# A change to a kernel

A Trainium2 kernel in raw Bass. Each change is traced through the code before it is run; then its result is given, and at the end why.

## The inputs

From the reference program:

~~~python
kernel_name = 'mk_recurrent_d4_jaxref_r8_c0a422'
~~~

The reference program's inputs, by name, type and shape:

~~~text
L0_attn_hidden_states: float32 [2, 1024, 128]
L0_attn_w_q: float32 [32, 128]
L0_attn_w_k: float32 [32, 128]
L0_attn_w_v: float32 [32, 128]
L0_attn_w_o: float32 [128, 32]
L0_attn_gate: float32 [1]
L0_attn_memory: float32 [32, 32]
L0_attn_memory_norm: float32 [32]
L0_ffn_cond: float32 [4, 512, 64]
L0_ffn_mask: float32 [4, 512]
L0_ffn_W_shared: float32 [128, 128]
L0_ffn_W_expert: float32 [128, 128]
L0_ffn_W_gate: float32 [128, 7]
L0_ffn_bias: float32 [128]
L1_attn_W_in: float32 [128, 512]
L1_attn_b_in: float32 [512]
L1_attn_W_xp: float32 [256, 64]
L1_attn_b_xp: float32 [64]
L1_attn_W_dt: float32 [256, 128]
L1_attn_b_dt: float32 [128]
L1_attn_W_out: float32 [256, 128]
L1_attn_b_out: float32 [128]
L1_attn_A_log: float32 [64]
L1_attn_D: float32 [128]
L1_ffn_norm_weight: float32 [128]
L1_ffn_router_w: float32 [8, 128]
L1_ffn_sw1: float32 [128, 512]
L1_ffn_sb1: float32 [512]
L1_ffn_sw2: float32 [512, 128]
L1_ffn_sb2: float32 [128]
L1_ffn_ew1: float32 [8, 128, 512]
L1_ffn_eb1: float32 [8, 512]
L1_ffn_ew2: float32 [8, 512, 128]
L1_ffn_eb2: float32 [8, 128]
L2_attn_w_G: float32 [8, 4, 128]
L2_attn_b_G: float32 [8, 4]
L2_attn_w_K: float32 [8, 64, 128]
L2_attn_w_V: float32 [8, 64, 128]
L2_attn_w_Q: float32 [8, 64, 128]
L2_attn_w_O: float32 [512, 128]
L2_attn_init_K_rec: float32 [4, 32, 64]
L2_attn_init_V_rec: float32 [4, 32, 64]
L2_ffn_W_r: float32 [128, 128]
L2_ffn_W_k: float32 [128, 128]
L2_ffn_W_v: float32 [128, 128]
L2_ffn_mu_r: float32 [128]
L2_ffn_mu_k: float32 [128]
L3_attn_w_qkv: float32 [192, 128]
L3_attn_w_out: float32 [128, 64]
L3_attn_b_out: float32 [128]
L3_ffn_router_w: float32 [16, 128]
L3_ffn_router_bias: float32 [16]
L3_ffn_up_proj: float32 [16, 128, 64]
L3_ffn_gate_proj: float32 [16, 128, 64]
L3_ffn_down_proj: float32 [16, 64, 128]
L3_ffn_sh_gate: float32 [128, 128]
L3_ffn_sh_up: float32 [128, 128]
L3_ffn_sh_down: float32 [128, 128]
~~~

## The kernel

This version passes the check below. Parts that the changes do not touch are left out, as marked.

~~~python
from contextlib import ExitStack
from itertools import zip_longest
import numpy as np
import concourse.bass as bass
from concourse import mybir
ALU = mybir.AluOpType
ACT = mybir.ActivationFunctionType
AX = mybir.AxisListType
F32 = mybir.dt.float32
BF16 = mybir.dt.bfloat16
U32 = mybir.dt.uint32
B, T, D = 2, 1024, 128
P = 128
GT = 512
G = T // GT
CT = 128
# ... lines 17 to 22 stand in the diff
E1, H1 = 8, 512
HJ = H1 // P
NH, NE, L, DK = 8, 4, 32, 64
NB = T // L
GB = GT // L
# ... lines 28 to 65 left out
    at, out = 0, {}
# ... lines 67 to 70 left out
class Steps:
    def __init__(self, sem, reached):
        self.sem, self.count, self.reached = sem, 0, reached
    def step(self, *milestone, by=1):
        self.count += by
        if milestone:
            self.reached[milestone] = (self.sem.name, self.count)
        return self.sem, by
def four_layers(nc, known, x_in, cf, cb, p0, s0, p1, b1, s1, eb2, ew1, ew2, p2, bg, p3, wout3, out):
    reached = {}
    with ExitStack() as ctx:
# ... lines 82 to 84 left out
        def sem(name):
            sems[name] = ctx.enter_context(nc.semaphore(name))
            return sems[name]
        def at(*milestone):
            name, value = known.get(milestone, ("next_x", 16))
            return sems[name], value
        def packed(tile, pack):
            where, _ = columns(pack)
# ... lines 93 to 105 left out
        W0, S0, S1 = packed(w0t, PACK0), packed(w0s, SMALL0), packed(w1s, SMALL1)
        W1 = packed(w1t, PACK1) | packed(w1b, BIAS1)
# ... lines 108 to 110 left out
        K, KB = packed(const, CONST), packed(constb, CONSTB)
        ident = K["ident"]
        center = K["center"]
        mean = K["mean"]
        ones = K["ones"][0:ST]
# ... lines 116 to 126 left out
        half1 = sb("half1", [P, 5])
# ... lines 128 to 133 left out
        xn = [xn_a[:, 1:T + 1], xn_b[:, :], xn_a[:, 1:T + 1], xn_b[:, :]]
        sq = sb("sq", [P, 2, GT])
        rs = sb("rs", [P, 2, GT])
# ... lines 137 to 153 left out
        xi = take([2, T])
        sr = take([2, GT])
        hx = take([2, GT])
        tx = take([2, GT])
        dab = take([GT])
        dpos = take([GT])
        decay = take([T], ST)
        bx = take([T], ST)
# ... lines 162 to 167 stand in the diff
        pr = take([2 * C, E1])
        top1 = take([2 * C, 8])
        idx1 = take([2 * C, 8], dt=U32)
        idf1 = take([2 * C, 8])
        wsm1 = take([2 * C, 4])
        oh1 = take([2, 2 * C, E1])
        cmb1 = take([2 * C, E1])
        cbt1 = take([2, GT], E1)
# ... lines 176 to 208 left out
        xr = take([GT])
# ... lines 210 to 252 left out
        ready = {n: sem(f"loaded_{n}") for n in ("first", "one", "experts", "two", "three")}
# ... lines 254 to 256 left out
        prog = {(e, l): Steps(sem(f"l{l}_{e}"), reached) for l in range(4)
                for e in ("tensor", "vector", "scalar", "gpsimd")}
        def gs(g):
            return slice(g * GT, (g + 1) * GT)
        def cs(c):
            return slice(c * CT, (c + 1) * CT)
        with nc.Block() as block:
            @block.sync
            def _(sp):
# ... lines 266 to 276 left out
            def _(pool):
# ... lines 278 to 281 left out
                pool.wait_ge(once.sem, once.count)
            @block.vector
            def _(dve):
                dve.wait_ge(ready["first"], 16 * 7)
                v = once_v
                def done():
                    dve.wait_ge(v.sem, v.count)
                nc.vector.tensor_scalar(half0[:], W0["bias"], 0.5, None, ALU.mult).then_inc(*v.step())
                nc.vector.tensor_scalar(half1[:, 0:4], W1["bin"], 0.5, None, ALU.mult).then_inc(*v.step())
                nc.vector.tensor_scalar(half1[:, 4:5], W1["sb2"], 0.5, None, ALU.mult).then_inc(*v.step())
                nc.vector.tensor_scalar(neg_bg[:], w_bg[:], -1.0, None, ALU.mult).then_inc(*v.step())
                nc.vector.tensor_reduce(flag[:, 2:3], W0["mnorm"], AX.X, ALU.add).then_inc(*v.step())
                done()
                nc.vector.tensor_scalar(flag[:, 2:3], flag[:, 2:3], EPS_MEM, None, ALU.is_ge).then_inc(*v.step())
                dve.wait_ge(once_a.sem, 1)
                nc.vector.tensor_scalar(flag[:, 3:4], flag[:, 3:4], 1.0, None, ALU.add).then_inc(*v.step())
# ... lines 298 to 301 left out
                nc.vector.tensor_scalar(flag[:, 0:1], flag[:, 3:4], -1.0, 1.0, ALU.mult, ALU.add).then_inc(*v.step())
                dve.wait_ge(once_a.sem, 2)
                nc.vector.tensor_scalar(neg_a[:], neg_a[:], -1.0, None, ALU.mult).then_inc(*v.step())
            @block.scalar
            def _(act):
                act.wait_ge(ready["first"], 16 * 7)
                nc.scalar.activation(flag[:, 3:4], W0["gate"], ACT.Exp, scale=-1.0).then_inc(*once_a.step())
                nc.scalar.activation(neg_a[:], S1["alog"], ACT.Exp).then_inc(*once_a.step())
        with nc.Fori(0, B) as b:
            with nc.Block(no_gpsimd_drain=True) as block:
# ... lines 312 to 315 left out
                def _(sp):
# ... lines 317 to 320 left out
                    for g in range(G):
                        sp.wait_ge(*at("x out", g))
                        sp.dma_start(ov[bass.ds(b * P, P), gs(g)], x[:, gs(g)]).then_inc(stores, 16)
# ... lines 324 to 326 left out
                def _(pe):
                    now = [0]
                    growing = set()
                    def step(*m):
                        growing.discard(m)
                        return prog["tensor", now[0]].step(*m)
                    def fresh(ring, *job):
                        while True:
                            i = rings[ring][turn[ring] % 4]
                            turn[ring] += 1
                            if owner.get(i) not in growing:
                                break
                        if job[0] in ("ff", "s", "o3"):
                            growing.add(job)
                        if i in owner:
                            pe.wait_ge(*at(*owner[i], "read"))
                        owner[i] = job
                        reached[job + ("bank",)] = i
                        return bank[i]
                    def mm(o, lhsT, rhs, start=True, stop=True):
                        return nc.tensor.matmul(o, lhsT, rhs, start=start, stop=stop, skip_group_check=True)
                    def norm(l, g):
                        if l:
# ... lines 350 to 358 stand in the diff
                    def layer0(g):
                        xg = xn[0][:, gs(g)]
                        pe.wait_ge(*at("xn", 0, g))
                        o = fresh("quick", "qk0", g)
                        mm(o[0:2 * DM], W0["wqk"], xg).then_inc(*step("qk0", g))
                        o = fresh("quick", "kvg0", g)
                        for c in range(C):
                            i = mm(o[:, c * KVG:(c + 1) * KVG], xg[:, cs(c)], W0["wkvg"])
# ... lines 367 to 403 left out
                        yield
                        o = fresh("quick", "ct0", g)
                        pe.wait_ge(*at("ctok", g))
                        for c in range(C):
                            i = nc.tensor.transpose(o[0:DM, cs(c)], ctok[:, g, c], ident[:])
                        i.then_inc(*step("ct0", g))
                        yield
                        o = fresh("slow", "s", 0, g)
                        pe.wait_ge(*at("comb0", g))
# ... lines 413 to 438 stand in the diff
                        def first(e):
                            for j in range(HJ):
                                w = W1["sw1"][:, cs(j)] if e == E1 else w_ew1[:, e, cs(j)]
                                mm(fresh("quick", "h1", g, e, j)[:], w, nm[:, gs(g)]).then_inc(*step("h1", g, e, j))
                        def second(e):
                            h = hid[:, e % 2]
                            if e == E1:
                                pe.wait_ge(*at("hid", g, e, 2))
                                pe.wait_ge(*at("hid", g, e, 3))
                                for j in range(HJ):
                                    i = mm(ff[:], W1["sw2"][:, cs(j)], h[:, j], start=False, stop=False)
                                i.then_inc(*step("eo", g, e))
                                return
                            o = fresh("slow", "eo", g, e)
                            pe.wait_ge(*at("hid", g, e, 2))
                            pe.wait_ge(*at("hid", g, e, 3))
                            for c in range(C):
                                for j in range(HJ):
                                    i = mm(o[:, cs(c)], h[:, j, cs(c)], w_ew2[:, e, j], start=j == 0,
# ... lines 458 to 487 stand in the diff
                            second(e - 1)
                        second(E1)
                        pe.wait_ge(*at("acc", g, E1 - 1))
                        for c in range(C):
                            i = mm(ff[:, cs(c)], acc[:, c], ident[:], start=False, stop=c == C - 1)
                        i.then_inc(*step("ff", 1, g))
                    def gates(g):
                        if g == 0:
                            pe.wait_ge(ready["two"], 32)
                        pe.wait_ge(*at("xn", 2, g))
                        mm(fresh("quick", "gt", g)[0:32], W2["wg"], xn[2][:, gs(g)]).then_inc(*step("gt", g))
                    def layer2_rec(g):
                        xg = xn[2][:, gs(g)]
                        for j in range(4):
                            mm(fresh("quick", "q2", g, j)[:], W2["wq"][:, cs(j)], xg).then_inc(*step("q2", g, j))
                        pe.wait_ge(*at("g3", g))
                        for e in range(NE):
                            mm(fresh("quick", "ga", g, e)[:], sel_e[:, e:e + 1].to_broadcast([96, P]), g3[:]).then_inc(*step("ga", g, e))
                        accs = {}
                        def spread(n):
                            he = n % NH * NE + n // NH
                            mm(fresh("quick", "gb", g, n)[:], sel_he[:, he:he + 1].to_broadcast([96, P]), g3[:]).then_inc(
# ... lines 510 to 597 left out
                    def entry3(g):
                        xg = xn[3][:, gs(g)]
# ... lines 600 to 613 left out
                    def layer3(g):
                        xg = xn[3][:, gs(g)]
# ... lines 616 to 648 left out
                        def first(k):
                            wg_, wu_ = ((W3["shg"], W3["shu"]) if k == EP3 else
                                        (W3["gate"][:, cs(k)], W3["up"][:, cs(k)]))
                            mm(fresh("quick", "gate3", g, k)[:], wg_, xg).then_inc(*step("gate3", g, k))
                            mm(fresh("quick", "up3", g, k)[:], wu_, xg).then_inc(*step("up3", g, k))
# ... lines 654 to 657 left out
                        def second(k):
                            pe.wait_ge(*at("hh3", g, k))
                            w = W3["shd"] if k == EP3 else W3["down"][:, cs(k)]
                            i = mm(ff[:], w, hh3[:, k % 3], start=k == EP3, stop=k == EP3 - 1)
                            i.then_inc(*(step("ff", 3, g) if k == EP3 - 1 else step("dn3", g, k)))
# ... lines 663 to 715 left out
                def psum(*job):
                    return bank[known.get(job + ("bank",), 0)]
                @block.scalar
                def _(act):
                    now = [0]
                    def step(*m):
                        return prog["scalar", now[0]].step(*m)
                    def after(*needs):
                        s = prog["scalar", now[0]]
                        if not s.count and now[0]:
                            s = prog["scalar", now[0] - 1]
                        if s.count:
                            act.wait_ge(s.sem, s.count)
                        for m in needs:
# ... lines 730 to 744 stand in the diff
                    def layer0(g):
                        after(("qk0", g))
                        qk = psum("qk0", g)[0:2 * DM]
                        fn(ek[:, g], qk, ACT.Relu, scale=-1.0).then_inc(*step())
                        after()
                        fn(ek[:, g], ek[:, g], ACT.Exp, scale=-1.0).then_inc(*step("ek", g))
                        yield
                        after(("kvg0", g))
                        kv = psum("kvg0", g)[:, 0:C * KVG].rearrange("p (c k) -> p c k", k=KVG)
                        fn(vtok0[:, g * C:(g + 1) * C, 0:DM], kv[:, :, DM:2 * DM], ACT.Copy).then_inc(
                            *step("vtok0", g))
                        fn(et[:, g], kv[:, :, 0:DM], ACT.Relu, scale=-1.0).then_inc(*step())
                        after()
                        fn(et[:, g], et[:, g], ACT.Exp, scale=-1.0).then_inc(*step("et", g))
                        yield
                        after(("gdiff", g))
                        fn(gw[:, g * C:(g + 1) * C, 1], gw[:, g * C:(g + 1) * C, 0], ACT.Exp).then_inc(
                            *step("gexp", g))
                        yield
                        after(("ff", 0, g))
                        fn(tz0[:, g], psum("ff", 0, g)[:], ACT.Tanh, scale=0.5, bias=half0[:]).then_inc(*step("tz", 0, g))
                        yield
                        after(("ct0", g))
# ... lines 768 to 794 stand in the diff
                                if e >= 2:
                                    needs.append(("eo", g, e - 2))
                                elif g == 1:
                                    needs.append(("eo", 0, E1 - 1 + (1 if e % 2 == 0 else 0)))
                                after(*needs)
                                bias = W1["sb1"][:, j:j + 1] if e == E1 else W1["eb1"][:, e * HJ + j:e * HJ + j + 1]
# ... lines 801 to 820 stand in the diff
                                gates(0)
                        gate(1, g, psum("ff", 1, g)[:], half1[:, 4:5], ("ff", 1, g))
                    def gates(g):
                        after(("gt", g), *([("g3", 0)] if g else []))
                        fn(gfm[:, 0], psum("gt", g)[0:32], ACT.Exp, scale=-1.0, bias=neg_bg[:]).then_inc(
                            *step("gt", g, "read"))
                    def layer2_rec(g):
                        if g == 0:
                            after(("x", 2, 1))
                        for j in range(4):
                            after(("q2", g, j), *([("s2", 0, GB - 1)] if g else []))
                            for half in range(2):
                                fn(qf[:, :, 2 * j + half], psum("q2", g, j)[half * 64:half * 64 + 64].rearrange(
                                    "p (l q) -> p l q", q=L), ACT.Copy, scale=DK ** -0.5).then_inc(*step("qf", g, j))
                            reached[("q2", g, j, "read")] = reached[("qf", g, j)]
                        for e in range(NE):
                            after(("ga", g, e), *([("rec", 0, NE - 1)] if g else []))
                            fn(abc[:, e, :, 1:L + 1],
                               psum("ga", g, e)[:].rearrange("p (l c) -> p l c", c=L), ACT.Relu, scale=-1.0,
                               bias=1.0).then_inc(*step("abc", g, e))
                            reached[("ga", g, e, "read")] = reached[("abc", g, e)]
                        for e in range(NE):
# ... lines 843 to 845 left out
                            fn(rec[:, 1 + g * GB:1 + (g + 1) * GB, 1:L + 1, e],
                               psum("gkv", g, e)[:].rearrange("p (l c) -> p l c", c=L), ACT.Copy).then_inc(
                                *step("gkv_s", g, e))
                            reached[("gkv", g, e, "read")] = reached[("gkv_s", g, e)]
                    def layer2_att(g):
                        for n, blocks in enumerate(VT_JOBS[g]):
                            after(("vt", g, n), *([("pv", 0, GB - 1)] if g else []))
                            k = len(blocks)
                            fn(vt[:, blocks[0]:blocks[0] + k], psum("vt", g, n)[:, 0:k * DK].rearrange(
                                "p (a b) -> p a b", b=DK), ACT.Copy).then_inc(*step("vt_s", g, n))
                            reached[("vt", g, n, "read")] = reached[("vt_s", g, n)]
                        def probs(l):
# ... lines 858 to 863 left out
                            for hg in range(2):
                                fn(prob[:, l % 3, hg], psum("s2", g, l)[:, hg * 256:hg * 256 + 256], ACT.Exp,
                                   bias=smx[:, l % 4, hg:hg + 1],
                                   accum_out=smx[:, l % 4, 2 + hg:3 + hg]).then_inc(*step("e2", g, l))
                            reached[("s2", g, l, "read")] = reached[("e2", g, l)]
                        def turned(l):
# ... lines 870 to 875 left out
                            fn(pt[:, l % 3], psum("pt", g, l)[:], ACT.Copy).then_inc(*step("pt_s", g, l))
                            reached[("pt", g, l, "read")] = reached[("pt_s", g, l)]
                        ahead = entry3(0)
                        for l in range(GB + 3):
                            if l == 2:
                                after(("r2", g))
                                fn(tr[:], psum("r2", g)[:], ACT.Tanh, scale=0.5).then_inc(*step("r2", g, "read"))
# ... lines 883 to 885 left out
                                fn(kr[:], kr[:], ACT.Square).then_inc(*step("kr", g))
                            if l == 6:
                                after(("of", g), *([("x", 3, 0)] if g else []))
                                fn(tz[:], of[:], ACT.Tanh, scale=0.25).then_inc(*step("tz", 2, g))
# ... lines 890 to 911 left out
                    def layer3(g):
                        def probs(c):
# ... lines 914 to 919 left out
                            for k in range(halves):
                                keys = min(GT, (n + 1) * CT - k * GT)
                                fn(p3b[:, n % 2, k * GT:k * GT + keys], psum("s3", n, k)[:, 0:keys], ACT.Exp,
                                   bias=sm3[:, n, 0:1], accum_out=sm3[:, n, 1 + k:2 + k]).then_inc(
                                    *step("e3", n, k))
                                reached[("s3", n, k, "read")] = reached[("e3", n, k)]
                        def turned(c):
                            n = g * C + c
                            halves = (n + 4) // 4
                            for k in range(halves):
                                kc = min(4, n + 1 - 4 * k)
                                after(("pt3", n, k), *([("pv3", n - 1, (n + 3) // 4 - 1)] if n else []))
                                fn(pt3[:, k, 0:kc], psum("pt3", n, k)[:, 0:kc * CT].rearrange(
                                    "p (a b) -> p a b", b=CT), ACT.Copy).then_inc(*step("pt3_s", n, k))
# ... lines 934 to 938 left out
                        for i in range(len(units) + 2):
                            if i < len(units):
# ... lines 941 to 947 left out
                                fn(tg3[:, i % 2], psum("gate3", g, k)[:], ACT.Tanh, scale=0.5).then_inc(
                                    *step("tg3", g, k))
                            if i == 2:
                                after(("ct3", g))
                                fn(ct3[:, g], psum("ct3", g)[0:48].bitcast(BF16)[:, 0:GT], ACT.Copy).then_inc(
# ... lines 953 to 960 left out
                            if i == len(units):
# ... lines 962 to 965 left out
                                fn(o3[:, g], psum("ob3", g)[0:DK], ACT.Copy).then_inc(*step("o3_s", g))
# ... lines 967 to 987 left out
                def _(dve):
                    now = [0]
                    v = nc.vector
                    def step(*m):
                        return prog["vector", now[0]].step(*m)
                    def after(*needs):
                        s = prog["vector", now[0]]
                        if not s.count and now[0]:
                            s = prog["vector", now[0] - 1]
                        if s.count:
                            dve.wait_ge(s.sem, s.count)
# ... lines 999 to 1008 stand in the diff
                            *step(*(("x", l + 1, g) if l < 3 else ("x out", g))))
                    def finish(l, g, gated, scale):
                        after(("s", l, g))
                        v.scalar_tensor_tensor(hz[:], psum("s", l, g)[:], scale, gated, ALU.mult, ALU.mult).then_inc(
                            *step("s", l, g, "read"))
                        add_up(l, g)
                    def merge(l, g, half_s, bias):
                        after(("ff", l, g), ("tz", l, g))
                        v.scalar_tensor_tensor(hz[:], psum("ff", l, g)[:], bias, half_s, ALU.add, ALU.mult).then_inc(
                            *step("ff", l, g, "read"))
                        after()
                        v.scalar_tensor_tensor(hz[:], tz[:], 1.0, hz[:], ALU.add, ALU.mult).then_inc(*step())
                        add_up(l, g)
                    def layer0(g):
# ... lines 1023 to 1026 left out
                        v.scalar_tensor_tensor(sgq[:, gs(g)], qk[0:DM], 0.0, ek[0:DM, g], ALU.max,
                                               ALU.add).then_inc(*step())
                        v.scalar_tensor_tensor(sgk[:, gs(g)], qk[DM:2 * DM], 0.0, ek[DM:2 * DM, g], ALU.max,
                                               ALU.add).then_inc(*step("sgk", g))
# ... lines 1031 to 1034 left out
                        v.scalar_tensor_tensor(ktok[:, cc], kv[:, :, 0:DM], 0.0, et[:, g], ALU.max,
                                               ALU.add).then_inc(*step("ktok0", g))
# ... lines 1037 to 1045 left out
                        v.tensor_scalar(gw[:, cc, 2], gw[:, cc, 1], 1.0, None, ALU.add).then_inc(*step())
# ... lines 1047 to 1051 left out
                        v.tensor_tensor(gw[:, cc, 5], gw[:, cc, 4], gw[:, cc, 3], ALU.add).then_inc(*step())
# ... lines 1053 to 1057 left out
                        for c in range(C):
                            n = g * C + c
                            after(("kv0", g))
                            v.tensor_tensor(state[:, n + 1], state[:, n], psum("kv0", g)[0:DM, c * 64:c * 64 + 64],
                                            ALU.add).then_inc(*step("state", g))
# ... lines 1063 to 1082 left out
                        v.tensor_tensor(ctok[:, g], parts[:, g, :, 0], parts[:, g, :, 1], ALU.add).then_inc(
# ... lines 1084 to 1086 left out
                        v.tensor_scalar(gz0[:, g], psum("ff", 0, g)[:], W0["bias"], 0.5, ALU.add, ALU.mult).then_inc(
                            *step("ff", 0, g, "read"))
                        after()
                        v.scalar_tensor_tensor(gz0[:, g], tz0[:, g], 1.0, gz0[:, g], ALU.add, ALU.mult).then_inc(
# ... lines 1091 to 1103 left out
                    def combination(g, idf, w1, w2, oh, cm, n, *name):
# ... lines 1105 to 1108 left out
                            v.tensor_tensor(oh[:, k, cc], io, idf[:, cc, k:k + 1].to_broadcast([P, C, n]),
                                            ALU.is_equal).then_inc(*step())
                        after()
                        for k, w in ((0, w1), (1, w2)):
                            v.tensor_tensor(oh[:, k, cc], oh[:, k, cc], w.to_broadcast([P, C, n]),
# ... lines 1114 to 1153 stand in the diff
                                if e >= 2:
                                    needs.append(("eo", g, e - 2))
                                elif g == 1:
                                    needs.append(("eo", 0, E1 - 1 + (1 if e % 2 == 0 else 0)))
                                after(*needs)
                                bias = W1["sb1"][:, j:j + 1] if e == E1 else W1["eb1"][:, e * HJ + j:e * HJ + j + 1]
                                v.tensor_scalar(hid[:, e % 2, j], psum("h1", g, e, j)[:], bias, 0.0, ALU.add,
                                                ALU.max).then_inc(*step("hid", g, e, j))
                                reached[("h1", g, e, j, "read")] = reached[("hid", g, e, j)]
                        def weigh(e):
                            after(("eo", g, e))
                            for c in range(C):
                                w = cmb1[:, g * C + c, e:e + 1]
                                src = psum("eo", g, e)[:, cs(c)]
                                if e == 0:
                                    i = v.tensor_scalar(acc[:, c], src, w, None, ALU.mult)
                                else:
# ... lines 1171 to 1186 stand in the diff
                        after(("xd", g))
# ... lines 1188 to 1194 stand in the diff
                        for e in range(4, E1 + 1):
                            weigh(e - 2)
                            relus(e)
                            if g:
                                next(ahead, None)
                                if e == E1:
                                    for _ in ahead:
                                        pass
                        weigh(E1 - 1)
                        merge(1, g, s1out[:], W1["sb2"])
# ... lines 1205 to 1211 left out
                    def gates(g):
                        after(("gt", g, "read"))
                        q = gfm[:]
                        v.tensor_scalar(q[:, 0], q[:, 0], 1.0, None, ALU.add).then_inc(*step())
# ... lines 1216 to 1232 left out
                    def shift(g):
# ... lines 1234 to 1238 left out
                        v.scalar_tensor_tensor(xr[:], dx[:], W2["mur"], before, ALU.mult, ALU.add).then_inc(
# ... lines 1240 to 1242 left out
                        v.scalar_tensor_tensor(xk[:], dx[:], W2["muk"], before, ALU.mult, ALU.add).then_inc(
                            *step("xk", g))
                    def mixed(g):
                        after(("r2", g, "read"), ("v2", g))
                        v.scalar_tensor_tensor(of[:], tr[:], 1.0, psum("v2", g)[:], ALU.add, ALU.mult).then_inc(
# ... lines 1248 to 1252 left out
                        v.scalar_tensor_tensor(hz[:], tz[:], 1.0, of[:], ALU.add, ALU.mult).then_inc(*step())
# ... lines 1254 to 1351 left out
                    def layer3(g):
# ... lines 1353 to 1365 left out
                        def scaled():
                            cc = slice(g * C, (g + 1) * C)
                            after(("o3", g))
                            if g == 1:
                                v.tensor_tensor(sm3[:, cc, 1], sm3[:, cc, 1], sm3[:, cc, 2], ALU.add).then_inc(*step())
# ... lines 1371 to 1377 left out
                        def inner(i, k):
                            after(("tg3", g, k))
                            v.scalar_tensor_tensor(h3[:, i % 2], tg3[:, i % 2], 1.0, psum("gate3", g, k)[:], ALU.add,
                                                   ALU.mult).then_inc(*step("hg3", g, k))
                            reached[("gate3", g, k, "read")] = reached[("hg3", g, k)]
                            needs = [("up3", g, k)]
                            if i >= 4:
                                needs.append(("dn3", g, k - 3))
                            elif i == 3:
                                needs.append(("dn3", g, EP3))
                            elif g:
                                needs.append(("ff", 3, 0))
                            after(*needs)
                            v.scalar_tensor_tensor(hh3[:, k % 3], h3[:, i % 2], 0.5, psum("up3", g, k)[:], ALU.mult,
                                                   ALU.mult).then_inc(*step("up3", g, k, "read"))
                            if k == EP3:
                                reached[("hh3", g, k)] = reached[("up3", g, k, "read")]
# ... lines 1395 to 1416 left out
                        v.tensor_scalar(s3h[:], psum("s", 3, g)[:], W3["bout"], 0.5, ALU.add, ALU.mult).then_inc(
# ... lines 1418 to 1428 left out
                    for g in range(G):
                        layer1(g)
                    now[0] = 2
                    for g in range(G):
                        layer2_rec(g)
                        layer2_att(g)
                    now[0] = 3
                    for g in range(G):
                        layer3(g)
# ... lines 1438 to 1443 stand in the diff
                            *prog["gpsimd", 1].step())
                        nc.gpsimd.tensor_tensor(xi[:, 1, gs(g)], xi[:, 1, gs(g)], sr[:, 1], ALU.mult).then_inc(
                            *prog["gpsimd", 1].step("z", g))
                        reached[("zp", g)] = reached[("z", g)]
            nc.all_engine_barrier()
# ... lines 1449 to 1453 left out
def kernel(**inputs):
# ... lines 1455 to 1503 left out
    _, known = build({})
    nc, _ = build(known)
    r = run(nc, [given], core_ids=[0])
    return np.ascontiguousarray(r.results[0]["out_x"].transpose(0, 2, 1))
~~~

## The check

Each version is built for the chip and then run in the instruction-level simulator with its race detector on. The run must end, and the outputs must be finite and agree with the reference within bounds. A version can fail by a data race, a semaphore race, a deadlock, NaN or inf, wrong values, a read of memory that it has not written, or a refusal by the build. The simulator fills memory that was never written with NaN and refuses most reads of bytes that still belong to an earlier tile.

## Change 1, to the kernel above

~~~diff
--- before.py
+++ after.py
@@ -17,6 +17,8 @@
 C = GT // CT
 DM = 32
 EPS_MEM = 1e-6
+EPS = 1e-5
+EPS_RMS = 1e-8
 NGATE = 7
 KVG = 2 * DM + NGATE
 ST = 64
@@ -162,6 +164,7 @@
         states = take([T], ST)
         ssum = take([GT])
         s1out = take([GT])
+        rs2 = s1out
         xd = take([GT])
         nm = take([T])
         acc = take([C, P])
@@ -350,9 +353,9 @@
                             pe.wait_ge(*at("x", l, g))
                         src = x if l else x0
                         mm(fresh("quick", "xc", l, g)[:], center[:], src[:, gs(g)]).then_inc(*step("xc", l, g))
-                    def variance(l, g, name="var"):
-                        pe.wait_ge(*at("sq", name, l, g))
-                        mm(fresh("quick", name, l, g)[:], mean[:], sq[:, g]).then_inc(*step(name, l, g))
+                    def variance(l, g):
+                        pe.wait_ge(*at("sq", l, g))
+                        mm(fresh("quick", "var", l, g)[:], mean[:], sq[:, g]).then_inc(*step("var", l, g))
                     def head(l, g):
                         norm(l, g)
                         variance(l, g)
@@ -413,26 +416,15 @@
                         mm(o[:], S0["wo"], comb0[:, g]).then_inc(*step("s", 0, g))
                     def layer1(g):
                         xg = xn[1][:, gs(g)]
-                        pe.wait_ge(*at("xn", 1, g))
-                        for j in range(4):
-                            mm(fresh("quick", "xr", g, j)[:], W1["win"][:, cs(j)], xg).then_inc(*step("xr", g, j))
-                        variance(1, g, "rms")
-                        o = fresh("quick", "dt", g)
-                        pe.wait_ge(*at("xi", g, 1))
-                        for j in range(2):
-                            i = mm(o[:], W1["wdt"][:, cs(j)], xi[:, j, gs(g)], start=j == 0, stop=j == 1)
-                        i.then_inc(*step("dt", g))
-                        o = fresh("quick", "bx", g)
-                        for j in range(2):
-                            i = mm(o[0:ST], W1["wxp"][:, j * ST:(j + 1) * ST], xi[:, j, gs(g)], start=j == 0,
-                                   stop=j == 1)
-                        i.then_inc(*step("bx", g))
                         o = fresh("quick", "rt1", g)
                         pe.wait_ge(*at("nm", g))
                         for c in range(C):
                             t = slice(g * GT + c * CT, g * GT + (c + 1) * CT)
                             i = mm(o[:, c * E1:(c + 1) * E1], nm[:, t], W1["rw"])
                         i.then_inc(*step("rt1", g))
+                        pe.wait_ge(*at("xn", 1, g))
+                        for j in range(4):
+                            mm(fresh("quick", "xr", g, j)[:], W1["win"][:, cs(j)], xg).then_inc(*step("xr", g, j))
                         ff = fresh("slow", "ff", 1, g)
                         if g == 0:
                             pe.wait_ge(ready["experts"], 32)
@@ -458,30 +450,44 @@
                                            stop=j == HJ - 1)
                             i.then_inc(*step("eo", g, e))
                         first(0)
+                        o = fresh("quick", "dt", g)
+                        pe.wait_ge(*at("xi", g, 1))
+                        for j in range(2):
+                            i = mm(o[:], W1["wdt"][:, cs(j)], xi[:, j, gs(g)], start=j == 0, stop=j == 1)
+                        i.then_inc(*step("dt", g))
+                        o = fresh("quick", "bx", g)
+                        for j in range(2):
+                            i = mm(o[0:ST], W1["wxp"][:, j * ST:(j + 1) * ST], xi[:, j, gs(g)], start=j == 0,
+                                   stop=j == 1)
+                        i.then_inc(*step("bx", g))
+                        first(1)
+                        coming = (1, 1) if g == 0 else (2, 0)
+                        norm(*coming)
+                        o = fresh("quick", "md", g)
+                        pe.wait_ge(*at("delta", g))
+                        mm(o[0:ST], mean[:, 0:ST], dab[:]).then_inc(*step("md", g))
+                        second(0)
+                        variance(*coming)
+                        first(2)
+                        second(1)
+                        o = fresh("quick", "ss", g)
+                        pe.wait_ge(*at("states", g))
+                        mm(o[:], ones[:], states[:, gs(g)]).then_inc(*step("ss", g))
                         o = fresh("quick", "cbt", g)
                         pe.wait_ge(*at("cmb1", g))
                         for c in range(C):
                             i = nc.tensor.transpose(o[0:E1, cs(c)], cmb1[:, g * C + c], ident[:])
                         i.then_inc(*step("cbt", g))
-                        first(1)
-                        head(*((1, 1) if g == 0 else (2, 0)))
-                        o = fresh("quick", "md", g)
-                        pe.wait_ge(*at("delta", g))
-                        mm(o[0:ST], mean[:, 0:ST], dab[:]).then_inc(*step("md", g))
-                        second(0)
-                        first(2)
-                        o = fresh("quick", "ss", g)
-                        pe.wait_ge(*at("states", g))
-                        mm(o[:], ones[:], states[:, gs(g)]).then_inc(*step("ss", g))
+                        first(3)
                         pe.wait_ge(*at("cbt_s", g))
                         mm(ff[:], w_eb2[:], cbt1[:, g], stop=False)
-                        second(1)
+                        second(2)
                         o = fresh("quick", "wo1", g)
                         pe.wait_ge(*at("z", g))
                         for j in range(2):
                             i = mm(o[:], W1["wout"][:, cs(j)], xi[:, j, gs(g)], start=j == 0, stop=j == 1)
                         i.then_inc(*step("wo1", g))
-                        for e in range(3, E1 + 1):
+                        for e in range(4, E1 + 1):
                             first(e)
                             if g and e == 4:
                                 gates(0)
@@ -730,15 +736,25 @@
                             act.wait_ge(*at(*m))
                     def fn(o, i, f, bias=0.0, scale=1.0, **kw):
                         return nc.scalar.activation(o, i, f, bias=bias, scale=scale, **kw)
-                    def rsqrt(l, g, eps, name):
-                        after((name, l, g))
-                        fn(rs[:, g], psum(name, l, g)[:], ACT.Ln, bias=eps).then_inc(*step(name, l, g, "read"))
-                        after()
-                        fn(rs[:, g], rs[:, g], ACT.Exp, scale=-0.5).then_inc(*step("rs", name, l, g))
+                    def square(l, g):
+                        after(("xc", l, g), *([("xn", l - 1, g)] if l else []))
+                        fn(sq[:, g], psum("xc", l, g)[:], ACT.Square).then_inc(*step("sq", l, g))
+                    def rsqrt(l, g):
+                        after(("var", l, g))
+                        fn(rs[:, g], psum("var", l, g)[:], ACT.Ln, bias=EPS).then_inc(*step("var", l, g, "read"))
+                        if l == 1:
+                            fn(rs2[:], psum("var", l, g)[:], ACT.Ln, bias=EPS * EPS_RMS, scale=1 + EPS_RMS).then_inc(
+                                *step())
+                            reached[("var", l, g, "read")] = (s_now().sem.name, s_now().count)
+                        after()
+                        fn(rs[:, g], rs[:, g], ACT.Exp, scale=-0.5).then_inc(*step("rs", l, g))
+                        if l == 1:
+                            fn(rs2[:], rs2[:], ACT.Exp, scale=-0.5).then_inc(*step("rs2", g))
+                    def s_now():
+                        return prog["scalar", now[0]]
                     def norm(l, g):
-                        after(("xc", l, g), *([("xn", l - 1, g)] if l else []))
-                        fn(sq[:, g], psum("xc", l, g)[:], ACT.Square).then_inc(*step("sq", "var", l, g))
-                        rsqrt(l, g, 1e-5, "var")
+                        square(l, g)
+                        rsqrt(l, g)
                     def gate(l, g, src, bias, *needs):
                         after(*needs, *([("x", l + 1, 0) if l < 3 else ("x out", 0)] if g else []))
                         fn(tz[:], src, ACT.Tanh, scale=0.5, bias=bias).then_inc(*step("tz", l, g))
@@ -768,27 +784,6 @@
                         fn(comb0[:, g], psum("ct0", g)[0:DM], ACT.Copy).then_inc(*step("comb0", g))
                         reached[("ct0", g, "read")] = reached[("comb0", g)]
                     def layer1(g):
-                        after(("xn", 1, g))
-                        fn(sq[:, g], xn[1][:, gs(g)], ACT.Square).then_inc(*step("sq", "rms", 1, g))
-                        for j in range(4):
-                            after(("xr", g, j), *([("xi", g, j - 2)] if j >= 2 else []))
-                            fn(tx[:, j % 2], psum("xr", g, j)[:], ACT.Tanh, scale=0.5,
-                               bias=half1[:, j:j + 1]).then_inc(*step("tx", g, j))
-                        rsqrt(1, g, 1e-8, "rms")
-                        after(("rt1", g))
-                        fn(pr[:, g * C:(g + 1) * C], psum("rt1", g)[:, 0:C * E1].rearrange(
-                            "p (c k) -> p c k", k=E1), ACT.Exp, scale=-1.0).then_inc(*step("rt1", g, "read"))
-                        after(("dt", g))
-                        fn(dab[:], psum("dt", g)[:], ACT.Abs, bias=W1["bdt"]).then_inc(*step())
-                        after()
-                        fn(dab[:], dab[:], ACT.Exp, scale=-1.0).then_inc(*step())
-                        after()
-                        fn(dab[:], dab[:], ACT.Ln, bias=1.0).then_inc(*step("dab", g))
-                        after(("bx", g))
-                        fn(bx[:, gs(g)], psum("bx", g)[0:ST], ACT.Identity, bias=S1["bxp"]).then_inc(
-                            *step("bx", g, "read"))
-                        fn(xd[:], xn[1][:, gs(g)], ACT.Identity, bias=W1["bout"], scale=W1["dskip"]).then_inc(
-                            *step("xd", g))
                         def relus(e):
                             for j in range(1, HJ, 2):
                                 needs = [("h1", g, e, j)]
@@ -801,20 +796,40 @@
                                 fn(hid[:, e % 2, j], psum("h1", g, e, j)[:], ACT.Relu, bias=bias).then_inc(
                                     *step("hid", g, e, j))
                                 reached[("h1", g, e, j, "read")] = reached[("hid", g, e, j)]
+                        after(("rt1", g))
+                        fn(pr[:, g * C:(g + 1) * C], psum("rt1", g)[:, 0:C * E1].rearrange(
+                            "p (c k) -> p c k", k=E1), ACT.Exp, scale=-1.0).then_inc(*step("rt1", g, "read"))
+                        for j in range(4):
+                            after(("xr", g, j), *([("tx1", g, j - 2)] if j >= 2 else [("tx1", 0, j + 2)] if g else []))
+                            fn(tx[:, j % 2], psum("xr", g, j)[:], ACT.Tanh, scale=0.5,
+                               bias=half1[:, j:j + 1]).then_inc(*step("tx", g, j))
                         relus(0)
-                        after(("cbt", g))
-                        fn(cbt1[:, g], psum("cbt", g)[0:E1], ACT.Copy).then_inc(*step("cbt_s", g))
-                        reached[("cbt", g, "read")] = reached[("cbt_s", g)]
+                        after(("dt", g))
+                        fn(dab[:], psum("dt", g)[:], ACT.Abs, bias=W1["bdt"]).then_inc(*step())
+                        after()
+                        fn(dab[:], dab[:], ACT.Exp, scale=-1.0).then_inc(*step())
+                        after()
+                        fn(dab[:], dab[:], ACT.Ln, bias=1.0).then_inc(*step("dab", g))
+                        after(("bx", g))
+                        fn(bx[:, gs(g)], psum("bx", g)[0:ST], ACT.Identity, bias=S1["bxp"]).then_inc(
+                            *step("bx", g, "read"))
+                        fn(xd[:], xn[1][:, gs(g)], ACT.Identity, bias=W1["bout"], scale=W1["dskip"]).then_inc(
+                            *step("xd", g))
                         relus(1)
-                        norm(*((1, 1) if g == 0 else (2, 0)))
+                        coming = (1, 1) if g == 0 else (2, 0)
+                        square(*coming)
                         after(("md", g))
                         fn(decay[:, gs(g)], psum("md", g)[0:ST], ACT.Exp, scale=neg_a[:]).then_inc(
                             *step("decay", g))
                         reached[("md", g, "read")] = reached[("decay", g)]
+                        rsqrt(*coming)
                         relus(2)
                         after(("ss", g))
                         fn(ssum[:], psum("ss", g)[:], ACT.Copy).then_inc(*step("ssum", g))
                         reached[("ss", g, "read")] = reached[("ssum", g)]
+                        after(("cbt", g))
+                        fn(cbt1[:, g], psum("cbt", g)[0:E1], ACT.Copy).then_inc(*step("cbt_s", g))
+                        reached[("cbt", g, "read")] = reached[("cbt_s", g)]
                         for e in range(3, E1 + 1):
                             relus(e)
                             if g and e == 4:
@@ -999,10 +1014,15 @@
                         for m in needs:
                             dve.wait_ge(*at(*m))
                     def norm(l, g):
-                        after(("rs", "var", l, g), *([("x", l, g)] if l else []))
+                        after(("rs", l, g), *([("x", l, g)] if l else []))
                         v.tensor_tensor(xn[l][:, gs(g)], psum("xc", l, g)[:], rs[:, g], ALU.mult).then_inc(
                             *step("xn", l, g))
                         reached[("xc", l, g, "read")] = reached[("xn", l, g)]
+                        if l == 1:
+                            dve.wait_ge(*at("rs2", g))
+                            v.scalar_tensor_tensor(nm[:, gs(g)], psum("xc", l, g)[:], W1["wn"], rs2[:], ALU.mult,
+                                                   ALU.mult).then_inc(*step("nm", g))
+                            reached[("xc", l, g, "read")] = reached[("nm", g)]
                     def add_up(l, g):
                         after()
                         v.tensor_tensor(x[:, gs(g)], (x if l else x0)[:, gs(g)], hz[:], ALU.add).then_inc(
@@ -1114,40 +1134,34 @@
                                             ALU.mult).then_inc(*step())
                         after()
                         v.tensor_tensor(cm[:, cc], oh[:, 0, cc], oh[:, 1, cc], ALU.add).then_inc(*step(*name))
-                    def layer1(g):
-                        for j in range(4):
-                            after(("tx", g, j), *([("zp", 0)] if g and j >= 2 else []))
-                            v.tensor_scalar(hx[:, j % 2], psum("xr", g, j)[:], W1["bin"][:, j:j + 1], 0.5, ALU.add,
-                                            ALU.mult).then_inc(*step())
-                            after()
-                            dst = xi[:, j, gs(g)] if j < 2 else sr[:, j - 2]
-                            v.scalar_tensor_tensor(dst, tx[:, j % 2], 1.0, hx[:, j % 2], ALU.add, ALU.mult).then_inc(
-                                *step("xi", g, j))
-                            reached[("xr", g, j, "read")] = reached[("xi", g, j)]
-                        after(("rs", "rms", 1, g))
-                        v.scalar_tensor_tensor(nm[:, gs(g)], xn[1][:, gs(g)], W1["wn"], rs[:, g], ALU.mult,
-                                               ALU.mult).then_inc(*step("nm", g))
+                    def route1(g):
                         cc = slice(g * C, (g + 1) * C)
                         after(("rt1", g, "read"))
                         v.tensor_scalar(pr[:, cc], pr[:, cc], 1.0, None, ALU.add).then_inc(*step())
+                        yield
                         after()
                         v.reciprocal(pr[:, cc], pr[:, cc]).then_inc(*step())
+                        yield
                         top2(g, pr, top1, idx1, idf1, E1)
                         v.scalar_tensor_tensor(wsm1[:, cc, 0], top1[:, cc, 0], 1e-6, top1[:, cc, 1], ALU.add,
                                                ALU.add).then_inc(*step())
+                        yield
                         after()
                         v.reciprocal(wsm1[:, cc, 1], wsm1[:, cc, 0]).then_inc(*step())
+                        yield
                         after()
                         for k in range(2):
                             v.tensor_tensor(wsm1[:, cc, 2 + k], top1[:, cc, k], wsm1[:, cc, 1], ALU.mult).then_inc(
                                 *step())
+                        yield
                         combination(g, idf1, wsm1[:, cc, 2:3], wsm1[:, cc, 3:4], oh1, cmb1, E1, "cmb1", g)
-                        after(("dab", g))
-                        v.tensor_scalar(dpos[:], psum("dt", g)[:], W1["bdt"], 0.0, ALU.add, ALU.max).then_inc(
-                            *step())
-                        after()
-                        v.tensor_tensor(dab[:], dab[:], dpos[:], ALU.add).then_inc(*step("delta", g))
-                        reached[("dt", g, "read")] = reached[("delta", g)]
+                    def layer1(g):
+                        def inner(j):
+                            after(("tx1", g, j), *([("zp", 0)] if g and j >= 2 else []))
+                            dst = xi[:, j, gs(g)] if j < 2 else sr[:, j - 2]
+                            v.scalar_tensor_tensor(dst, psum("xr", g, j)[:], W1["bin"][:, j:j + 1], hx[:, j % 2], ALU.add,
+                                                   ALU.mult).then_inc(*step("xi", g, j))
+                            reached[("xr", g, j, "read")] = reached[("xi", g, j)]
                         def relus(e):
                             for j in range(0, HJ, 2):
                                 needs = [("h1", g, e, j)]
@@ -1171,16 +1185,31 @@
                                     i = v.scalar_tensor_tensor(acc[:, c], src, w, acc[:, c], ALU.mult, ALU.add)
                                 i.then_inc(*step("acc", g, e))
                             reached[("eo", g, e, "read")] = reached[("acc", g, e)]
+                        routing = route1(g)
+                        for j in range(4):
+                            inner(j)
+                            if j < 3:
+                                next(routing)
                         relus(0)
+                        next(routing)
                         relus(1)
-                        norm(*((1, 1) if g == 0 else (2, 0)))
+                        after(("dab", g))
+                        v.tensor_scalar(dpos[:], psum("dt", g)[:], W1["bdt"], 0.0, ALU.add, ALU.max).then_inc(
+                            *step())
+                        after()
+                        v.tensor_tensor(dab[:], dab[:], dpos[:], ALU.add).then_inc(*step("delta", g))
+                        reached[("dt", g, "read")] = reached[("delta", g)]
+                        for _ in routing:
+                            pass
                         after(("decay", g), ("bx", g, "read"))
                         v.tensor_tensor_scan(states[:, gs(g)], decay[:, gs(g)], bx[:, gs(g)],
                                              states[:, g * GT - 1:g * GT] if g else 0.0, ALU.mult,
                                              ALU.add).then_inc(*step("states", g))
                         weigh(0)
+                        norm(*((1, 1) if g == 0 else (2, 0)))
                         relus(2)
                         weigh(1)
+                        relus(3)
                         after(("wo1", g), ("ssum", g))
                         v.tensor_tensor(s1out[:], psum("wo1", g)[:], ssum[:], ALU.mult).then_inc(
                             *step("wo1", g, "read"))
@@ -1188,7 +1217,6 @@
                         v.tensor_tensor(s1out[:], s1out[:], xd[:], ALU.add).then_inc(*step())
                         after()
                         v.tensor_scalar(s1out[:], s1out[:], 0.5, None, ALU.mult).then_inc(*step("s", 1, g))
-                        relus(3)
                         ahead = gates(0)
                         if g:
                             dve.wait_ge(ready["two"], 32)
@@ -1438,6 +1466,14 @@
                 @block.gpsimd
                 def _(pool):
                     for g in range(G):
+                        for j in range(4):
+                            pool.wait_ge(*at("tx", g, j))
+                            if j >= 2:
+                                pool.wait_ge(*at("xi", g, j - 2))
+                            elif g:
+                                pool.wait_ge(*at("xi", 0, j + 2))
+                            nc.gpsimd.tensor_scalar(hx[:, j % 2], tx[:, j % 2], 1.0, 0.5, ALU.add, ALU.mult).then_inc(
+                                *prog["gpsimd", 1].step("tx1", g, j))
                         pool.wait_ge(*at("xi", g, 3))
                         pool.wait_ge(*at("bx", g))
                         nc.gpsimd.tensor_tensor(xi[:, 0, gs(g)], xi[:, 0, gs(g)], sr[:, 0], ALU.mult).then_inc(
~~~

### Trace

1. The diff, hunk by hunk.
 - Constants: `EPS`, `EPS_RMS`.
 - `rs2 = s1out`: an SBUF alias, no growth.
 - PE `variance`: milestone names lose the "var"/"rms" part.
 - PE `layer1`: rt1 moves ahead of xr; the rms matmul goes; dt and bx move after `first(0)`; `norm`/`variance` are split around md and `second(0)`; cbt moves after ss; `first(3)` is hoisted. This changes the order of jobs on the quick PSUM ring.
 - Scalar: `square`, and `rsqrt` with a second pair of activations into `rs2`; the `layer1` order changes; `tx` now waits on `tx1`.
 - Vector: `norm` writes `nm`; `route1` becomes a generator; `inner(j)` reads `hx`; delta moves after `relus(1)`; `norm` moves after `weigh(0)`; `relus(3)` moves up.
 - Pool: four `tensor_scalar` into `hx`, milestone `tx1`, semaphore l1_gpsimd.

2. `rs2` aliases `s1out`: can the two lives overlap? The (1,1) values are written by scalar during `layer1(0)` and read by `norm(1,1)` on vector. The first `s1out` write of g=0, `v.tensor_tensor(s1out[:], psum("wo1", g)[:], ssum[:]...`, comes later on vector, behind an `after(...)` that waits on the vector count. For the (1,0) values: PE's rt1 waits `at("nm", 0)` and scalar's `after(("rt1", g))` precedes `rsqrt(1,1)`, so the read of `rs2` ends before the overwrite. For g=1 `coming` is (2,0), which skips `rs2`. The lives are disjoint.

3. Is the folded norm the same number? Formerly nm = xn·wn/sqrt(mean(xn²)+1e-8), with mean(xn²)=var/(var+EPS). Multiplying through gives xc·wn/sqrt(var·(1+EPS_RMS)+EPS·EPS_RMS), exactly the new scale and bias. The scale rounds to 1.0 in fp32, an error of 1e-8. In `rsqrt`, both Ln passes precede `after()`, which waits for the second one too; `("var", l, g, "read")` is moved to that second count. The value is right. Whether bias 1e-13 needs a registered constant is not decided here.

4. Who writes `hx`, and is it ordered? Pool writes `hx[:, j % 2]` after `at("tx", g, j)`; for j≥2 also after `xi(g, j-2)`, and for g=1, j<2 after `xi(0, j+2)`. Vector's `inner(j)` waits `("tx1", g, j)`. Scalar reuses `tx[:, j % 2]` after `tx1(g, j-2)`, or `tx1(0, j+2)` when g=1. All operands are in SBUF, so Pool touches no PSUM; vector's `scalar_tensor_tensor` has one PSUM tensor. The value (xr+bin)·0.5·(tanh+1) matches. First, middle and last trips close.

5. Reading `W1["wn"]` earlier, in `norm(1,0)`: is it loaded? The once block already reads `W1["bin"]` and `W1["sb2"]` after `ready["first"]`, but which pack holds wn is left out. Not decided here.

6. Does the new PE order still free quick banks in time? The ring is `rings[ring][turn[ring] % 4]`, and a reused bank does `pe.wait_ge(*at(*owner[i], "read"))`. Numbering quick jobs of `layer1(0)` from rt1=0: xr 1–4; h1(0,j) 5–8; dt 9; bx 10; h1(1,j) 11–14; xc(1,1) 15; md 16; var 17; h1(2,j) 18–21. Each job n waits for the reader of n−4.
 - xr3 (4) waits for rt1's read, which scalar issues first in its `layer1`.
 - h1(0,0..3) (5–8) wait for xr0..3, read by `inner(0..3)`, all before vector's `relus(0)`.
 - dt (9) waits for h1(0,0), read by vector `relus(0)`.
 - bx (10) waits for h1(0,1), read by scalar `relus(0)`.
 - h1(1,0) (11) waits for h1(0,2), vector `relus(0)`; h1(1,1) (12) waits for h1(0,3), scalar `relus(0)`.
 - h1(1,2) (13) waits for job 9, dt.

7. What is `("dt", 0, "read")`? Vector sets `reached[("dt", g, "read")] = reached[("delta", g)]`, the step of the `tensor_tensor` that adds `dpos` to `dab`. Scalar's Abs reads dt as well, but it does not define the milestone. So h1(1,2) cannot issue until delta completes.

8. Where is delta in vector's stream? The new order is `relus(0)`, `next(routing)`, `relus(1)`, then `after(("dab", g))`, dpos, delta. `relus(1)` runs `for j in range(0, HJ, 2)` with HJ=4, so j=0 and j=2, with `needs = [("h1", g, e, j)]`. At j=2 vector waits for the h1(0,1,2) milestone, which PE gives only on that matmul's completion. PE waits for delta before it; vector waits for it before delta. That is a cycle of two in-order queues.

9. Could something break the cycle? The `growing` test only skips banks owned by ff, s or o3. If such a bank sat in the quick ring, the effective ring would be shorter: with three banks h1(1,1) (12) would wait on dt (9), and PE would stall there, still before h1(1,2). More than four slots are excluded by `% 4`. `second(0)` and its slow bank come after `first(1)`. The Trainium skill describes reordering on TensorE only as LDWEIGHTS pulled ahead, with MATMULs in program order, so h1(1,2) cannot pass, and VectorE is a strict FIFO. In the version before, dt's delta stood ahead of vector's `relus(0)` and dt ahead of every h1, so this cycle is new.

10. Are the waits real in the final build? `known` comes from the first build, and both milestones are recorded there, so the `("next_x", 16)` default is not taken. In the first trip, l0 work is finished, scalar computes dab and the bx read, then blocks in `relus(1)` at j=3, since h1(1,3) follows h1(1,2). No engine left can advance delta.

11. The remaining part briefly: job 19, h1(2,1), waits for xc(1,1), now read by nm after `weigh(0)`. That needs only decay, eo(0), rs and rs2, none of which depends on jobs 18 and later. First(3), cbt_s and wo1 likewise close.

12. Weighing: the constant bias is undecided, and so is wn's pack, in unseen lines. The PE–vector cycle at h1(0,1,2) against delta is present on every schedule, in the first loop trip with g=0. The forecast is a run that stops with PE waiting for the dt bank and vector waiting for h1.

Verdict before the run: it deadlocks (chance of passing: 5 in 100).

### Result

The version deadlocked.

~~~text
DeadlockException: Deadlock detected!
simulate(): machine quiescent with 15 timeline(s) still parked — deadlock:
  Core 0: PE waits for DVE, DVE waits for PE.
  The program has branches, so an instruction said to be still to come may never run.
  Core 0: PE is stuck at I-324 (Matmult, kernel.py:350): l1_vector (Sem115) is 20 and must be >= 23. DVE I-3150 (TensorScalarPtr, kernel.py:1162) adds 1 on each pass of its loop, and DVE is stuck in that loop at I-3191; 176 more instructions would add to it.
  Core 0: DVE is stuck at I-3191 (TensorScalarPtr, kernel.py:1174): l1_tensor (Sem114) is 13 and must be >= 14. PE I-292 (Matmult, kernel.py:350) adds 1 on each pass of its loop, and PE is stuck in that loop at I-324; 118 more instructions would add to it.
  Core 0: ACT is stuck at I-2164 (Activation, kernel.py:738): l1_tensor (Sem114) is 13 and must be >= 15. PE I-292 (Matmult, kernel.py:350) adds 1 on each pass of its loop, and PE is stuck in that loop at I-324; 118 more instructions would add to it.
  Core 0: PL is stuck at I-4579 (EventSemaphore, just before kernel.py:1475): l1_scalar (Sem116) is 13 and must be >= 39. ACT I-2127 (Activation, kernel.py:738) adds 1 on each pass of its loop
~~~

## Trying a fix

Steps 7 and 8 found this cycle. DVE's 20 ends with hid(0,1,0); hid(0,1,2), `dpos` and delta are 21, 22, 23, so PE waits for delta. PE's 13 is h1(0,1,1), and DVE wants 14, h1(0,1,2). Delta has to precede `relus(1)`.

~~~diff
--- before.py
+++ after.py
@@ -1193,5 +1193,4 @@
                         relus(0)
                         next(routing)
-                        relus(1)
                         after(("dab", g))
                         v.tensor_scalar(dpos[:], psum("dt", g)[:], W1["bdt"], 0.0, ALU.add, ALU.max).then_inc(
@@ -1200,4 +1199,5 @@
                         v.tensor_tensor(dab[:], dab[:], dpos[:], ALU.add).then_inc(*step("delta", g))
                         reached[("dt", g, "read")] = reached[("delta", g)]
+                        relus(1)
                         for _ in routing:
                             pass
~~~

Delta now needs only dab, which ScalarE makes after `relus(0)` and dt; dt needs no h1 of expert 1. Delta becomes count 21, frees the bank for h1(0,1,2), and the two hid steps are 22 and 23. Later bank waits close for both groups, since VectorE's `norm` still precedes `relus(2)`. The run had already passed `norm(1, 0)` without complaint. The remaining risk is a fault later in the trip, in left-out lines or in the numerical bounds. Chance of passing: 85 in 100.

The patched version passed the check.

The pass confirms that releasing `dt` before the j=2 turn ends the cycle; the patched version was not run on a chip. "Delta has to precede `relus(1)`" is too strong: the j=2 turn alone needs the release. The forecast's "needs only dab" omits VectorE's `relus(0)`, routing steps and dpos. The patch over-orders: VectorE's j=0 relu of expert 1, free before, now waits for dab and delta.

## Why change 1 failed

The rule is in `fresh`: a quick bank comes back four jobs later, and its next job waits for the old owner's "read". That milestone must therefore be recorded, in the reader's queue, ahead of everything that needs the new job. Before the change `dt` and delta stood ahead of the relus, so their order was safe.

A chip would hang too (not run): the Trainium skill keeps VectorE strict FIFO and MATMULs in program order, and lists unsatisfiable semaphore waits as a cause of hangs.

The trace in hindsight. The forecast was right, by the right cause. Steps 6 to 8 decided it.

Step 11 is false in "needs only decay, eo(0), rs and rs2": the scan ahead also waits for `("bx", g, "read")`, and `norm` for `("x", l, g)`. Neither forms a new cycle, so the finding stands.

Step 10's "l0 work is finished" rested on left-out lines; the l1 counts agree with it. Step 9 allowed for a three-bank ring; PE got past h1 of expert 1, j=1, which fits four.

The pass of the patched version, which leaves those lines unchanged, settles for the check step 3's doubt over the constant bias and step 5's over `W1["wn"]`.

To carry over. When a job on a ring of banks is moved, find the instruction that records its "read", and check that its engine does not first wait, directly or through another engine, for the next job on that same bank or for any job queued behind that one. Release the bank at its last actual reader, with every other reader ordered before it.
